# A change to a kernel

A Trainium2 kernel in Tile for eight cores. Each change is traced through the code before it is run; then its result is given, and at the end why.

## The inputs

From the reference program:

~~~python
kernel_name = 'mk_seq_preln_d1_jaxref_r8_8f780b'
~~~

The reference program's inputs, by name, type and shape, before any split over the cores:

~~~text
L0_attn_x: bfloat16 [4, 1024, 128]
L0_attn_ln_w: bfloat16 [128]
L0_attn_ln_b: bfloat16 [128]
L0_attn_wq: bfloat16 [16, 128, 8]
L0_attn_wk: bfloat16 [16, 128, 8]
L0_attn_wv: bfloat16 [16, 128, 8]
L0_attn_wo: bfloat16 [128, 128]
L0_ffn_rw: bfloat16 [8, 128]
L0_ffn_rb: bfloat16 [8]
L0_ffn_w1: bfloat16 [8, 128, 512]
L0_ffn_b1: bfloat16 [8, 512]
L0_ffn_w2: bfloat16 [8, 512, 128]
L0_ffn_b2: bfloat16 [8, 128]
L0_ffn_sw1: bfloat16 [128, 512]
L0_ffn_sb1: bfloat16 [512]
L0_ffn_sw2: bfloat16 [512, 128]
L0_ffn_sb2: bfloat16 [128]
~~~

## The kernel

This version passes the check below.

~~~python
from concourse import mybir, bass
F32 = mybir.dt.float32
BF = mybir.dt.bfloat16
H16 = mybir.dt.float16
U32 = mybir.dt.uint32
I32 = mybir.dt.int32
ACT = mybir.ActivationFunctionType
ALU = mybir.AluOpType
AX = mybir.AxisListType
ET = mybir.EngineType
EPS = 1e-5
CAP = 512.0
SC = 1.0 / (8.0 ** 0.5)
SLO, SHI = 1e-30, 1e30
PAY = 68
def input_shard_spec():
    return {"L0_attn_x": (("core_a", "core_b"), None, None)}
def kernel(tc, ins, outs):
    nc = tc.nc
    pid = nc.partition_id()
    par = pid % 2
    V, G, PE, S = nc.vector, nc.gpsimd, nc.tensor, nc.scalar
    with tc.tile_pool(name="sb", bufs=1) as sb, \
            tc.tile_pool(name="wk", bufs=2) as wk, \
            tc.tile_pool(name="pp", bufs=8) as ppool, \
            tc.tile_pool(name="ps", bufs=1, space=bass.MemoryType.PSUM) as ps:
        xd = ins["L0_attn_x"]
        x_k = sb.tile([128, 8, 128], BF, name="x_k")
        x_o = sb.tile([128, 4, 128], BF, name="x_o")
        x_rows = xd[0]
        x_par = x_rows.rearrange("(t p two) d -> two p t d", two=2, p=128)
        x_blk = x_rows.rearrange("(k p) d -> p k d", p=128)
        nc.sync.dma_start(out=x_k[:, 0:2], in_=x_blk[:, 0:2])
        nc.scalar.dma_start(out=x_k[:, 2:4], in_=x_blk[:, 2:4])
        lnwb = sb.tile([128, 2], BF, name="lnwb")
        nc.scalar.dma_start(out=lnwb[:, 0:1], in_=ins["L0_attn_ln_w"][:].rearrange("(p o) -> p o", o=1))
        nc.scalar.dma_start(out=lnwb[:, 1:2], in_=ins["L0_attn_ln_b"][:].rearrange("(p o) -> p o", o=1))
        wraw = {}
        for nm, eng in (("q", nc.sync), ("k", nc.sync), ("v", nc.scalar)):
            w = sb.tile([128, 16, 8], BF, name="wraw_" + nm)
            eng.dma_start(out=w[:], in_=ins["L0_attn_w" + nm][:].rearrange("h d e -> d h e"))
            wraw[nm] = w[:].rearrange("p h e -> p (h e)")
        nc.sync.dma_start(out=x_k[:, 4:8], in_=x_blk[:, 4:8])
        nc.sync.dma_start(out=x_o[:], in_=x_par[bass.ds(par, 1)].rearrange("o p t d -> p (o t) d"))
        wo_raw = sb.tile([128, 128], BF, name="wo_raw")
        nc.sync.dma_start(out=wo_raw[:], in_=ins["L0_attn_wo"][:])
        rw_raw = sb.tile([8, 128], BF, name="rw_raw")
        nc.sync.dma_start(out=rw_raw[:], in_=ins["L0_ffn_rw"][:])
        rb_bc = sb.tile([128, 8], BF, name="rb_bc")
        nc.sync.dma_start(out=rb_bc[:], in_=ins["L0_ffn_rb"][:].rearrange("(o e) -> o e", o=1).broadcast_to([128, 8]))
        w1r = sb.tile([128, 9, 512], BF, name="w1r")
        w1l = sb.tile([128, 9, 512], BF, name="w1l")
        b1r = sb.tile([9, 512], BF, name="b1r")
        w2r = sb.tile([128, 9, 4, 128], BF, name="w2r")
        b2bc = sb.tile([128, 9, 128], BF, name="b2bc")
        nc.sync.dma_start(out=w1r[:, 0:8, :], in_=ins["L0_ffn_w1"][:].rearrange("e d f -> d e f"))
        nc.sync.dma_start(out=w1l[:, 0:8, :], in_=ins["L0_ffn_w1"][:, 127:128, :].rearrange("e o f -> o e f").broadcast_to([128, 8, 512]))
        nc.sync.dma_start(out=w1r[:, 8, :], in_=ins["L0_ffn_sw1"][:])
        nc.sync.dma_start(out=w1l[:, 8, :], in_=ins["L0_ffn_sw1"][127:128, :].broadcast_to([128, 512]))
        nc.sync.dma_start(out=b1r[0:8, :], in_=ins["L0_ffn_b1"][:])
        nc.sync.dma_start(out=b1r[8:9, :], in_=ins["L0_ffn_sb1"][:].rearrange("(o f) -> o f", o=1))
        nc.sync.dma_start(out=w2r[:, 0:8], in_=ins["L0_ffn_w2"][:].rearrange("e (c p) d -> p e c d", c=4))
        nc.sync.dma_start(out=w2r[:, 8], in_=ins["L0_ffn_sw2"][:].rearrange("(c p) d -> p c d", c=4))
        nc.sync.dma_start(out=b2bc[:, 0:8], in_=ins["L0_ffn_b2"][:].rearrange("(o e) f -> o e f", o=1).broadcast_to([128, 8, 128]))
        nc.sync.dma_start(out=b2bc[:, 8], in_=ins["L0_ffn_sb2"][:].rearrange("(o f) -> o f", o=1).broadcast_to([128, 128]))
        mhalf = sb.tile([128, 4], F32, name="mhalf")
        jmp = sb.tile([128, 128], F32, name="jmp")
        bi = sb.tile([128, 16], F32, name="bi")
        mi = sb.tile([128, 64], F32, name="mi")
        iota8 = sb.tile([128, 8], F32, name="iota8")
        id16 = sb.tile([128, 128], H16, name="id16")
        bml = sb.tile([128, 16], F32, name="bml")
        bm = sb.tile([128, 16], H16, name="bm")
        BM = sb.tile([128, 16, 128], H16, name="BM")
        ln_wb = sb.tile([128, 2], F32, name="ln_wb")
        cm2 = sb.tile([128, 2, 64], BF, name="cm2")
        zz = sb.tile([128, 512], BF, name="zz")
        VA = sb.tile([128, 8, 16, 10], H16, name="VA")
        pz = [sb.tile([128, 16, 128], BF, name="pz%d" % i) for i in range(2)]
        m127 = sb.tile([128, 2], F32, name="m127")
        id32 = sb.tile([128, 128], F32, name="id32")
        strict_m1 = sb.tile([128, 128], BF, name="strict_m1")
        incl_m1 = sb.tile([128, 128], BF, name="incl_m1")
        avg = sb.tile([128, 128], BF, name="avg")
        onesb = sb.tile([128, 128], BF, name="onesb")
        smask = sb.tile([128, 8, 16], BF, name="smask")
        idb = sb.tile([128, 128], BF, name="idb")
        cmask = sb.tile([128, 64], BF, name="cmask")
        def consts_a():
            G.iota(bi[:], pattern=[[-8, 16]], base=0, channel_multiplier=1, allow_small_or_imprecise_dtypes=True)
            G.iota(jmp[:], pattern=[[1, 128]], base=0, channel_multiplier=-1, allow_small_or_imprecise_dtypes=True)
            G.iota(mi[:], pattern=[[2, 64]], base=0, channel_multiplier=-1, allow_small_or_imprecise_dtypes=True)
            G.iota(iota8[:], pattern=[[1, 8]], base=0, channel_multiplier=0, allow_small_or_imprecise_dtypes=True)
            V.memset(zz[:], 0.0)
            V.memset(mhalf[:], -0.5)
            V.memset(VA[:, :, :, 8:9], 1.0)
            V.tensor_single_scalar(bml[:], bi[:], 7.0, op=ALU.is_le)
            V.scalar_tensor_tensor(bm[:], bi[:], 0.0, bml[:], ALU.is_ge, ALU.mult)
            V.tensor_single_scalar(id16[:], jmp[:], 0.0, op=ALU.is_equal)
            V.tensor_copy(BM[:, 0:8], bm[:, 0:8].unsqueeze(2).broadcast_to([128, 8, 128]))
            G.memset(pz[0][:, :, 0:64], 0.0)
            G.memset(pz[1][:, :, 0:64], 0.0)
        def consts_b():
            V.tensor_single_scalar(cm2[:, 0, :], mi[:], 0.0, op=ALU.is_ge)
            V.tensor_single_scalar(cm2[:, 1, :], mi[:], -1.0, op=ALU.is_ge)
            V.tensor_copy(cmask[:], cm2[:, bass.ds(par, 1), :].rearrange("p o f -> p (o f)"))
            V.tensor_copy(idb[:], id16[:])
        def consts_c():
            V.tensor_copy(BM[:, 8:16], bm[:, 8:16].unsqueeze(2).broadcast_to([128, 8, 128]))
        def consts_e():
            V.tensor_single_scalar(m127[:, 1:2], jmp[:, 0:1], -126.5, op=ALU.is_le)
            V.tensor_single_scalar(m127[:, 0:1], jmp[:, 0:1], -126.5, op=ALU.is_ge)
            V.tensor_single_scalar(id32[:], jmp[:], 0.0, op=ALU.is_equal)
        def consts_f():
            G.tensor_scalar(strict_m1[:], jmp[:], 0.0, 1.0, ALU.is_gt, ALU.subtract)
            G.tensor_scalar(incl_m1[:], jmp[:], 0.0, 1.0, ALU.is_ge, ALU.subtract)
            G.memset(onesb[:], 1.0)
            G.memset(avg[:], 1.0 / 128.0)
            G.memset(smask[:], 1.0)
            G.memset(smask[:, :, 0:1], 0.0)
        KT = sb.tile([128, 1024], H16, name="KT")
        QBD = sb.tile([128, 4, 16, 128], H16, name="QBD")
        zx = sb.tile([128, 4, 128], F32, name="zx")
        x1 = sb.tile([128, 4, 128], F32, name="x1")
        uT = sb.tile([128, 512], H16, name="uT")
        mine = sb.tile([128, PAY], BF, name="mine")
        rwT = sb.tile([128, 8], F32, name="rwT")
        w1c = sb.tile([128, 9, 4, 128], H16, name="w1c")
        prepd = {}
        def prep_lnA(t):
            st = wk.tile([128, 2, 6], F32, name="st")
            mv = wk.tile([128, 2, 2], F32, name="mv")
            for i in range(2):
                V.bn_stats(st[:, i, :], x_k[:, 2 * t + i, :])
            for i in range(2):
                V.bn_aggr(mv[:, i, :], st[:, i, :])
            rs = wk.tile([128, 2], F32, name="rs")
            V.tensor_single_scalar(mv[:, :, 1], mv[:, :, 1], EPS * EPS / (1.0 + EPS), op=ALU.add)
            G.tensor_tensor(rs[:], mv[:, :, 1], mhalf[:, 0:2], ALU.pow)
            prepd[t] = (mv, rs)
        def prep_lnB(t):
            mv, rs = prepd[t]
            yn = wk.tile([128, 2, 128], H16, name="yn")
            for i in range(2):
                (V if t < 2 else G).tensor_scalar(yn[:, i], x_k[:, 2 * t + i, :], mv[:, i, 0:1], rs[:, i:i + 1], ALU.subtract, ALU.mult)
            prepd[t] = yn
        def prep_trP(t):
            yn = prepd[t]
            tp = ps.tile([128, 2, 128], H16, name="tp", tag="misc")
            for i in range(2):
                PE.transpose(tp[:, i, :], yn[:, i], id16[:])
            prepd[t] = tp
        def prep_trV(t):
            tp = prepd[t]
            yT = wk.tile([128, 2, 128], H16, name="yT")
            V.tensor_scalar(yT[:], tp[:], ln_wb[:, 0:1], ln_wb[:, 1:2], ALU.mult, ALU.add)
            prepd[t] = yT
        def prep_tr(t):
            prep_trP(t)
            prep_trV(t)
        def prep_q(t):
            prep_qP(t)
            prep_qV(t)
        def prep_qP(t):
            qp = ps.tile([128, 256], F32, name="qp", tag="misc")
            PE.matmul(qp[:], lhsT=wraw["q"], rhs=prepd[t][:].rearrange("p a b -> p (a b)"), start=True, stop=True)
            qts[t] = qp
        def prep_qV(t):
            qp = qts[t]
            QT = wk.tile([128, 128], H16, name="QT")
            V.tensor_copy(QT[:], qp[:].rearrange("p (i two) -> p two i", two=2)[:, bass.ds(par, 1), :].rearrange("p o i -> p (o i)"))
            qts[t] = QT
        def prep_k(t):
            kp = ps.tile([128, 256], F32, name="kp", tag="acc" if t == 0 else "misc")
            PE.matmul(kp[:], lhsT=wraw["k"], rhs=prepd[t][:].rearrange("p a b -> p (a b)"), start=True, stop=True)
            (S.copy if t == 0 else V.tensor_copy)(KT[:, t * 256:(t + 1) * 256], kp[:])
        qts = {}
        def qbd(t, h0, h1):
            V.tensor_tensor(QBD[:, t, h0:h1, :], qts[t][:].unsqueeze(1).broadcast_to([128, h1 - h0, 128]), BM[:, h0:h1, :], ALU.mult)
        def prep_v(t):
            yT = prepd[t]
            vp = ps.tile([128, 2, 128], F32, name="vp", tag="acc" if t == 0 else "misc")
            for j in range(2):
                PE.matmul(vp[:, j, :], lhsT=yT[:, j, :], rhs=wraw["v"], start=True, stop=True)
            V.tensor_copy(VA[:, 2 * t:2 * t + 2, :, 0:8], vp[:].rearrange("p j (h e) -> p j h e", e=8))
        ownd = {}
        def own_st(t):
            st = wk.tile([128, 2, 6], F32, name="st4")
            mv = sb.tile([128, 2, 2], F32, name="mv4_%d" % t)
            for i in range(2):
                V.bn_stats(st[:, i, :], x_o[:, t + i, :])
            for i in range(2):
                V.bn_aggr(mv[:, i, :], st[:, i, :])
            V.tensor_single_scalar(mv[:, :, 1], mv[:, :, 1], EPS, op=ALU.add)
            rs = sb.tile([128, 2], F32, name="rs4_%d" % t)
            G.tensor_tensor(rs[:], mv[:, :, 1], mhalf[:, 0:2], ALU.pow)
            for i in range(2):
                ownd[t + i] = (mv[:, i, 0:1], rs[:, i:i + 1])
        def own_zx(t):
            mu, rs = ownd[t]
            zt = wk.tile([128, 128], F32, name="zt")
            G.tensor_scalar(zt[:], x_o[:, t, :], mu, rs, ALU.subtract, ALU.mult)
            G.tensor_tensor(zx[:, t, :], zt[:], x_o[:, t, :], ALU.add)
        def rw_prep():
            rp = ps.tile([128, 8], BF, name="rp", tag="misc")
            PE.transpose(rp[:], rw_raw[:], idb[0:8, 0:8])
            V.tensor_copy(rwT[:], rp[:])
        b1h = sb.tile([9, 512], H16, name="b1h")
        def w1_prep(e):
            V.tensor_tensor(w1c[:, e].rearrange("p c f -> p (c f)"), w1r[:, e, :], w1l[:, e, :], ALU.subtract)
            if e == 0:
                G.tensor_copy(b1h[:], b1r[:])
            if e == 8:
                nc.sync.dma_start(out=w1c[127:128].rearrange("p e c f -> p e (c f)"), in_=b1h[:])
        units = []
        for t in range(4):
            diag = [(t, 2 * t, 0, False), (t, 2 * t, 1, False), (t, 2 * t + 1, 0, True)]
            old = [(t, kb, hg, False) for kb in range(2 * t) for hg in range(2)]
            units += old[:8] + diag + old[8:]
        def scores(u):
            t, kb, hg, half = u
            sc = ps.tile([128, 2, 512], F32, name="sc", tag="sc", bufs=3)
            for b_ in range(2):
                if half:
                    rhs = QBD[:, t, 8 * b_:8 * b_ + 8, 64:128]
                    o = sc[:, b_, :].rearrange("p (h q) -> p h q", q=64)
                else:
                    h0 = 8 * hg + 4 * b_
                    rhs = QBD[:, t, h0:h0 + 4, :]
                    o = sc[:, b_, :].rearrange("p (h q) -> p h q", q=128)
                PE.matmul(o, lhsT=KT[:, kb * 128:(kb + 1) * 128], rhs=rhs, start=True, stop=True)
            return sc
        def expo(u, sc):
            t, kb, hg, half = u
            p = ppool.tile([128, 1024], BF, name="p")
            S.activation(p[:], sc[:].rearrange("p a b -> p (a b)"), ACT.Exp, scale=SC)
            return p
        def mask(u, p):
            t, kb, hg, half = u
            if half:
                V.tensor_tensor(pz[t % 2][:, :, 64:128], p[:].rearrange("p (h q) -> p h q", q=64),
                                cmask[:].unsqueeze(1).broadcast_to([128, 16, 64]), ALU.mult)
                return pz[t % 2]
            if kb == 2 * t:
                pv = p[:].rearrange("p (h q) -> p h q", q=128)
                (V if hg == 0 and t > 0 else G).tensor_tensor(pv[:, :, 0:64], pv[:, :, 0:64], cmask[:].unsqueeze(1).broadcast_to([128, 8, 64]), ALU.mult)
            return p
        acc = {}
        def av(u, p):
            t, kb, hg, half = u
            if "a" not in acc:
                acc["a"] = ps.tile([128, 2, 16, 16], F32, name="acc", tag="acc")
            a = acc["a"]
            if t not in acc:
                acc[t] = True
                PE.matmul(a[:, t % 2].rearrange("p a b -> p (a b)"), lhsT=zz[:, 0:128], rhs=zz[:, 0:256], start=True, stop=False, skip_group_check=True)
            if half:
                for h in range(16):
                    PE.matmul(a[:, t % 2, h, 0:9], lhsT=p[:, h, :], rhs=VA[:, kb, h, 0:9], start=False, stop=False, skip_group_check=True)
            else:
                for k in range(8):
                    h = 8 * hg + k
                    PE.matmul(a[:, t % 2, h, 0:9], lhsT=p[:, k * 128:(k + 1) * 128], rhs=VA[:, kb, h, 0:9], start=False, stop=False, skip_group_check=True)
        pd = {}
        def post0(t):
            a = acc["a"]
            rec = wk.tile([128, 16], F32, name="rec")
            at = wk.tile([128, 16, 8], H16, name="at")
            if t < 3:
                aS = wk.tile([128, 16, 9], F32, name="aS")
                V.tensor_copy(aS[:], a[:, t % 2, :, 0:9])
                src = aS
            else:
                src = a[:, t % 2]
            V.reciprocal(rec[:], src[:, :, 8])
            V.tensor_tensor(at[:], src[:, :, 0:8], rec[:].unsqueeze(2).broadcast_to([128, 16, 8]), ALU.mult)
            pd[t] = at
            aSd[t] = rec
        aSd = {}
        def guard(t):
            rec = aSd[t]
            okl = wk.tile([128, 16], F32, name="okl")
            V.tensor_single_scalar(okl[:], rec[:], SLO, op=ALU.is_ge)
            ok = wk.tile([128, 16], F32, name="ok")
            V.scalar_tensor_tensor(ok[:], rec[:], SHI, okl[:], ALU.is_le, ALU.mult)
            with nc.allow_low_precision("counts up to 16 are exact in bf16"):
                V.tensor_reduce(mine[:, 64 + t:65 + t], ok[:], AX.X, ALU.add)
        def post1(t):
            at = pd[t]
            atp = ps.tile([128, 128], H16, name="atp", tag="misc")
            PE.transpose(atp[:], at[:].rearrange("p h e -> p (h e)"), id16[:])
            aT = wk.tile([128, 128], H16, name="aT")
            V.tensor_copy(aT[:], atp[:])
            pd[t] = aT
        def post2(t):
            aT = pd[t]
            op = ps.tile([128, 128], F32, name="op", tag="misc")
            PE.matmul(op[:], lhsT=aT[:], rhs=wo_raw[:], start=True, stop=True)
            V.tensor_tensor(x1[:, t, :], op[:], zx[:, t, :], ALU.add)
            st = wk.tile([128, 6], F32, name="st2")
            V.bn_stats(st[:], x1[:, t, :])
            mv = wk.tile([128, 2], F32, name="mv2")
            V.bn_aggr(mv[:], st[:])
            rs = wk.tile([128, 1], F32, name="rs2")
            V.tensor_single_scalar(mv[:, 1:2], mv[:, 1:2], EPS, op=ALU.add)
            G.tensor_tensor(rs[:], mv[:, 1:2], mhalf[:, 0:1], ALU.pow)
            pd[t] = (mv, rs)
        def post2b(t):
            mv, rs = pd[t]
            u = wk.tile([128, 128], F32, name="u")
            V.tensor_scalar(u[:], x1[:, t, :], mv[:, 0:1], rs[:], ALU.subtract, ALU.mult)
            pd[t] = u
        def post3(t):
            u = pd[t]
            up = ps.tile([128, 128], F32, name="up", tag="misc")
            PE.transpose(up[:], u[:], id32[:])
            u32 = wk.tile([128, 128], F32, name="u32")
            V.tensor_copy(u32[:], up[:])
            pd[t] = u32
        def post4(t):
            u32 = pd[t]
            lg = ps.tile([128, 8], F32, name="lg", tag="misc")
            PE.matmul(lg[:], lhsT=u32[:], rhs=rwT[:], start=True, stop=False)
            PE.matmul(lg[:], lhsT=id16[:], rhs=rb_bc[:], start=False, stop=True)
            mx = wk.tile([128, 8], F32, name="mx")
            V.max(mx[:], lg[:])
            ix = wk.tile([128, 8], U32, name="ix")
            V.max_index(ix[:], mx[:], lg[:])
            V.tensor_tensor(mine[:, 0:64].rearrange("p (s t e) -> p s t e", s=2, t=4)[:, :, t, :], iota8[:].unsqueeze(1).broadcast_to([128, 2, 8]),
                            ix[:, 0:2].unsqueeze(2).broadcast_to([128, 2, 8]), ALU.is_equal)
        def post5(t):
            V.tensor_scalar(uT[:, t * 128:(t + 1) * 128], pd[t][:], m127[:, 0:1], m127[:, 1:2], ALU.mult, ALU.add)
        with tc.manual_schedule():
            consts_a()
            wps = ps.tile([128, 2, 512], F32, name="wps", tag="sc", bufs=3)
            def warm(k, n=512):
                for _ in range(k):
                    PE.matmul(wps[:, 0, 0:n], lhsT=zz[:, 0:128], rhs=zz[:, 0:n], start=True, stop=True)
            warm(9)
            prep_lnA(0)
            prep_lnA(1)
            prep_lnB(0)
            prep_trP(0)
            consts_c()
            V.tensor_scalar(ln_wb[:, 0:1], lnwb[:, 0:1], (1.0 + EPS) ** -0.5, None, ALU.mult)
            V.tensor_copy(ln_wb[:, 1:2], lnwb[:, 1:2])
            prep_trV(0)
            warm(1)
            prep_lnB(1)
            prep_qP(0)
            prep_k(0)
            prep_qV(0)
            prep_trP(1)
            warm(1)
            qbd(0, 0, 4)
            qbd(0, 4, 8)
            scs = {0: scores(units[0])}
            prep_trV(1)
            qbd(0, 8, 16)
            prep_qP(1)
            scs[1] = scores(units[1])
            prep_qV(1)
            consts_b()
            prep_v(0)
            side = {}
            def at_iter(n, f, *a):
                side.setdefault(n, []).append((f, a))
            sched = [
                (0, qbd, 1, 0, 8),
                (1, qbd, 1, 8, 16), (1, prep_lnA, 2), (1, prep_k, 1),
                (2, prep_lnB, 2), (2, prep_v, 1),
                (3, prep_lnA, 3), (3, prep_lnB, 3),
                (4, own_st, 0),
                (5, own_zx, 0), (5, prep_tr, 2),
                (6, prep_q, 2), (6, post0, 0),
                (7, qbd, 2, 0, 8),
                (8, qbd, 2, 8, 16), (8, post1, 0),
                (9, consts_e), (9, rw_prep),
                (10, post2, 0),
                (11, w1_prep, 0), (11, prep_tr, 3), (11, own_zx, 1),
                (12, prep_k, 2), (12, post2b, 0),
                (13, post3, 0), (13, own_st, 2),
                (14, post0, 1), (14, prep_q, 3),
                (15, w1_prep, 1), (15, post4, 0), (15, consts_f),
                (16, post1, 1), (16, post5, 0), (16, w1_prep, 2),
                (17, qbd, 3, 0, 8), (17, prep_k, 3),
                (18, qbd, 3, 8, 16),
                (19, post2, 1), (19, guard, 0),
                (20, prep_v, 2),
                (21, w1_prep, 3), (21, prep_v, 3), (21, post2b, 1),
                (22, post3, 1), (22, w1_prep, 4),
                (23, w1_prep, 5), (23, own_zx, 2),
                (24, post4, 1), (24, w1_prep, 6),
                (25, post0, 2),
                (26, own_zx, 3), (26, post1, 2), (26, post5, 1),
                (27, post2, 2),
                (28, w1_prep, 7), (28, guard, 1),
                (29, post2b, 2),
                (30, w1_prep, 8), (30, post3, 2),
                (32, post4, 2),
                (33, post5, 2), (33, guard, 2),
            ]
            for it in sched:
                at_iter(it[0], it[1], *it[2:])
            N = len(units)
            LAG = 3
            ps_ = {}
            nav = 0
            for n, u in enumerate(units):
                p = expo(u, scs.pop(n))
                if n + 2 < N:
                    scs[n + 2] = scores(units[n + 2])
                for f, a in side.get(n, []):
                    f(*a)
                ps_[n] = (u, mask(u, p))
                for _ in range(2):
                    lag = min(LAG, max(1, N - n))
                    if nav in (3, 10, 21):
                        lag += 1
                    if nav <= n - lag:
                        av(*ps_.pop(nav))
                        nav += 1
            for n in range(nav, N):
                av(*ps_.pop(n))
            M = sb.tile([128, 4, 9], F32, name="M")
            ysb = {}
            hsd = {}
            def ffn_hA(e, cps=(0, 1)):
                if e not in hsd:
                    hsd[e] = wk.tile([128, 4, 384], BF, name="hs", bufs=5)
                hs = hsd[e]
                for cp in cps:
                    sc = ps.tile([128, 2, 512], F32, name="sc", tag="sc", bufs=3)
                    for c in range(2):
                        PE.matmul(sc[:, c, 0:384], lhsT=w1c[:, e, 2 * cp + c, :], rhs=uT[:, 0:384], start=True, stop=True)
                    S.activation(hs[:, 2 * cp:2 * cp + 2, :], sc[:, :, 0:384], ACT.Gelu)
            yps = {}
            def ymm(e, bias=False):
                hs = hsd.pop(e)
                y = ps.tile([128, 3, 128], F32, name="y", tag="misc" if e in (1, 5, 7) else "acc")
                if bias:
                    PE.matmul(y[:], lhsT=avg[:], rhs=b2bc[:, e].unsqueeze(1).broadcast_to([128, 3, 128]), start=True, stop=False, skip_group_check=True)
                for k in range(3):
                    for c in range(4):
                        PE.matmul(y[:, k, :], lhsT=hs[:, c, k * 128:(k + 1) * 128], rhs=w2r[:, e, c, :], start=(c == 0 and not bias), stop=(c == 3), skip_group_check=bias)
                yps[e] = y
            def yev(e, eng=V):
                yy = sb.tile([128, 3, 128], BF, name="ysb%d" % e)
                eng.tensor_tensor(yy[:], yps.pop(e)[:], b2bc[:, e].unsqueeze(1).broadcast_to([128, 3, 128]), ALU.add)
                ysb[e] = yy
            def comb01(e):
                for t in range(2):
                    V.scalar_tensor_tensor(x1[:, t, :], ysb[e][:, t, :], M[:, t, e:e + 1], x1[:, t, :], ALU.mult, ALU.add)
                mb = M[:, 2, e:e + 1].broadcast_to([128, 128])
                xt = wk.tile([128, 128], F32, name="xt")
                G.tensor_tensor(xt[:], ysb[e][:, 2, :], mb, ALU.mult)
                G.tensor_tensor(x1[:, 2, :], x1[:, 2, :], xt[:], ALU.add)
            ys = sb.tile([128, 4, 128], F32, name="ys")
            Mi = M[:].bitcast(U32)
            def combY(e):
                y = yps.pop(e)
                V.copy_predicated(ys[:, 0:3, :], Mi[:, 0:3, e:e + 1].broadcast_to([128, 3, 128]), y[:])
            every = sb.tile([128, 8, PAY], BF, name="every")
            al = [sb.tile([128, 8, 128], BF, name="all%d" % t) for t in range(4)]
            ccd = {}
            def exchange():
                cc = ccd["cc"]
                inc = cc.remote_dma_broadcast_einops(every[:], mine[:], remote_sem=cc.sems[4], repeat="R p f -> S p R f")
                cc.wait_inc(cc.sems[4], inc, acquire=[every[:]])
            odst = outs[0][:].rearrange("b (t p h) d -> t p b (h d)", t=4, h=2)
            outt = [sb.tile([128, 128], BF, name="out%d" % t) for t in range(4)]
            def send(t):
                cc = ccd["cc"]
                V.tensor_tensor(outt[t][:], x1[:, t, :], ys[:, t, :], ALU.add)
                inc = cc.remote_dma_broadcast_einops(al[t][:], outt[t][:], remote_sem=cc.sems[t], repeat="R p f -> S p R f")
                cc.wait_inc(cc.sems[t], inc, acquire=[al[t][:]])
                nc.sync.dma_start(out=odst[t], in_=al[t][:].rearrange("p (b h) d -> p b (h d)", h=2))
            evh = every[:].rearrange("p (b h) f -> p b h f", h=2)
            def Eh(k, h):
                return evh[:, :, h, 32 * k:32 * k + 32]
            E1 = every[:, :, 0:32]
            E2 = every[:, :, 32:64]
            rt = {}
            def te(x):
                return x.rearrange("p b (t e) -> p b t e", e=8)
            def prefix_a(A0, A1, key):
                s1 = wk.tile([128, 8, 16], BF, name="s1")
                V.tensor_tensor(s1[:].rearrange("p e (b t) -> p b t e", t=4), te(A0), te(A1), ALU.add)
                inc_ = wk.tile([128, 8, 16], BF, name="inc_")
                V.tensor_tensor_scan(inc_[:].rearrange("p e b -> p (e b)"), smask[:].rearrange("p e b -> p (e b)"),
                                     s1[:].rearrange("p e b -> p (e b)"), 0.0, ALU.mult, ALU.add)
                rt["s" + key] = (A0, A1, s1, inc_)
            def prefix_b(key, total):
                A0, A1, s1, inc_ = rt["s" + key]
                P = ps.tile([128, 33, 8], F32, name="P" + key, tag="misc")
                Pv = P[:, 0:32, :].rearrange("p (b h t) e -> p h b t e", b=4, h=2)
                s1v = s1[:].rearrange("p e (b t) -> p b t e", t=4)
                incv = inc_[:].rearrange("p e (b t) -> p b t e", t=4)
                def mm(out, lhsT, rhs, st):
                    PE.matmul(out, lhsT=lhsT, rhs=rhs, start=st, stop=False, skip_group_check=True)
                mm(Pv[:, 0], strict_m1[:], s1v, True)
                mm(Pv[:, 0], onesb[:], incv, False)
                mm(Pv[:, 1], onesb[:], incv, True)
                mm(Pv[:, 1], strict_m1[:], te(A1), False)
                mm(Pv[:, 1], incl_m1[:], te(A0), False)
                if total:
                    mm(P[:, 32, :], onesb[:], inc_[:, :, 15], True)
                rt["P" + key] = P
            def route1b():
                P1 = rt["P1"]
                ovE = wk.tile([128, 8, 32], BF, name="ovE")
                V.scalar_tensor_tensor(ovE[:], P1[:, 0:32, :].rearrange("p (r t) e -> p r (t e)", t=4), CAP, E1, ALU.is_ge, ALU.mult)
                ovf = sb.tile([128, 32], BF, name="ovf")
                with nc.allow_low_precision("sums of one-hots"):
                    V.tensor_reduce(ovf[:], ovE[:].rearrange("p r (t e) -> p (r t) e", e=8), AX.X, ALU.add)
                E2m = sb.tile([128, 8, 32], BF, name="E2m")
                V.tensor_tensor(te(E2m[:]), te(E2), ovf[:].rearrange("p (r t) -> p r t", t=4).unsqueeze(3).broadcast_to([128, 8, 4, 8]), ALU.mult)
                E2h = E2m[:].rearrange("p (b h) f -> p b h f", h=2)
                prefix_a(E2h[:, :, 0], E2h[:, :, 1], "2")
                used = sb.tile([128, 8], F32, name="used")
                V.tensor_single_scalar(used[:], P1[:, 32, :], CAP, op=ALU.min)
                kp = sb.tile([128, 4, 8], F32, name="kp")
                V.tensor_tensor(kp[:].rearrange("p t e -> p (t e)"), E1[:, bass.ds(pid, 1)].rearrange("p o f -> p (o f)"),
                                ovE[:, bass.ds(pid, 1)].rearrange("p o f -> p (o f)"), ALU.subtract)
                rt.update(ovf=ovf, used=used, E2m=E2m, kp=kp)
            def route2b():
                ovf, used, E2m, kp, P2 = rt["ovf"], rt["used"], rt["E2m"], rt["kp"], rt["P2"]
                ow = bass.ds(pid * 4, 4)
                e2o = E2m[:, bass.ds(pid, 1)].rearrange("p o (t e) -> p (o t) e", e=8)
                pu = wk.tile([128, 4, 8], F32, name="pu")
                V.tensor_tensor(pu[:], P2[:, ow, :], used[:].unsqueeze(1).broadcast_to([128, 4, 8]), ALU.add)
                V.tensor_tensor(pu[:], pu[:], e2o, ALU.mult)
                val = wk.tile([128, 4], F32, name="val")
                V.tensor_reduce(val[:], pu[:], AX.X, ALU.add)
                tk = wk.tile([128, 4], F32, name="tk")
                V.tensor_single_scalar(tk[:], val[:], CAP, op=ALU.is_lt)
                V.scalar_tensor_tensor(M[:, :, 8], val[:], CAP, ovf[:, ow], ALU.is_ge, ALU.mult)
                m2 = wk.tile([128, 4, 8], F32, name="m2")
                V.tensor_tensor(m2[:], e2o, tk[:].unsqueeze(2).broadcast_to([128, 4, 8]), ALU.mult)
                V.tensor_tensor(M[:, :, 0:8], m2[:], kp[:], ALU.add)
            hB = {}
            def ffn_hB(e):
                ne = min(2, 9 - e)
                sc = ps.tile([128, 2, 512], F32, name="sc", tag="sc", bufs=3)
                for k in range(ne):
                    for c in range(4):
                        PE.matmul(sc[:, k, c * 128:(c + 1) * 128], lhsT=w1c[:, e + k, c, :], rhs=uT[:, 384:512], start=True, stop=True)
                hs = wk.tile([128, 2, 4, 128], BF, name="hsB", bufs=5)
                S.activation(hs[:, 0:ne].rearrange("p a c f -> p a (c f)"), sc[:, 0:ne, :], ACT.Gelu)
                hB[e] = hs
            def ymmB(e):
                ne = min(2, 9 - e)
                y = ps.tile([128, 2, 128], F32, name="yB", tag=("acc", "misc")[(e // 2) % 2])
                hs = hB.pop(e)
                PE.matmul(y[:, 0:ne], lhsT=avg[:], rhs=b2bc[:, e:e + ne], start=True, stop=False, skip_group_check=True)
                for k in range(ne):
                    for c in range(4):
                        PE.matmul(y[:, k, :], lhsT=hs[:, k, c, :], rhs=w2r[:, e + k, c, :], start=False, stop=(c == 3), skip_group_check=True)
                for k in range(ne):
                    V.copy_predicated(ys[:, 3, :], Mi[:, 3, e + k:e + k + 1].broadcast_to([128, 128]), y[:, k, :])
            flag = sb.tile([1, 1], I32, name="flag")
            def unsafe_count():
                cnt = wk.tile([128, 1], F32, name="cnt")
                V.tensor_reduce(cnt[:], every[:, :, 64:68], AX.XY, ALU.add)
                bad = wk.tile([128, 1], BF, name="bad")
                V.tensor_single_scalar(bad[:], cnt[:], 511.5, op=ALU.is_lt)
                nb = ps.tile([1, 1], F32, name="nb", tag="misc")
                PE.matmul(nb[:], lhsT=bad[:], rhs=onesb[:, 0:1], start=True, stop=True)
                V.tensor_copy(flag[:], nb[:])
            def tail(slow):
                with tc.collective(replica_groups=[list(range(8))], shared_outs=[every[:]] + [a[:] for a in al], sems=5) as cc:
                    ccd["cc"] = cc
                    ffn_hA(0)
                    ffn_hA(1, (0,))
                    G.memset(ys[:], 0.0)
                    if not slow:
                        post0(3)
                    post1(3)
                    post2(3)
                    ffn_hA(1, (1,))
                    ffn_hA(2, (0,))
                    ymm(0)
                    ffn_hA(2, (1,))
                    if not slow:
                        guard(3)
                    post2b(3)
                    yev(0)
                    post3(3)
                    ffn_hA(3, (0,))
                    post4(3)
                    exchange()
                    post5(3)
                    ffn_hA(3, (1,))
                    ymm(1)
                    yev(1)
                    ffn_hA(4)
                    ymm(2)
                    ffn_hA(5)
                    prefix_a(Eh(0, 0), Eh(0, 1), "1")
                    yev(2)
                    prefix_b("1", True)
                    ffn_hA(6, (0,))
                    route1b()
                    ymm(3)
                    yev(3)
                    ffn_hA(6, (1,))
                    prefix_b("2", False)
                    route2b()
                    ffn_hA(7, (0,))
                    ymm(4)
                    yev(4)
                    ffn_hA(7, (1,))
                    ymm(5, True)
                    combY(5)
                    comb01(0)
                    ffn_hA(8)
                    ymm(6, True)
                    combY(6)
                    comb01(1)
                    ffn_hB(0)
                    ymm(7, True)
                    combY(7)
                    comb01(2)
                    ffn_hB(2)
                    ymm(8, True)
                    combY(8)
                    comb01(3)
                    comb01(4)
                    ffn_hB(4)
                    if not slow:
                        unsafe_count()
                    for t in range(3):
                        send(t)
                    ymmB(0)
                    ffn_hB(6)
                    ymmB(2)
                    ffn_hB(8)
                    for e in (4, 6, 8):
                        ymmB(e)
                    send(3)
            tail(False)
        n_unsafe = nc.values_load(flag[0:1, 0:1], min_val=0, max_val=128)
        with tc.If(n_unsafe > 0):
            ng2 = sb.tile([128, 2, 256], BF, name="ng2")
            qi = sb.tile([128, 256], F32, name="qi")
            G.iota(qi[:], pattern=[[1, 256]], base=0, channel_multiplier=-2, allow_small_or_imprecise_dtypes=True)
            V.tensor_scalar(ng2[:, 0, :], qi[:], 0.0, -1e30, ALU.is_gt, ALU.mult)
            V.tensor_scalar(ng2[:, 1, :], qi[:], 1.0, -1e30, ALU.is_gt, ALU.mult)
            ngq = sb.tile([128, 256], BF, name="ngq")
            V.tensor_copy(ngq[:], ng2[:, bass.ds(par, 1), :].rearrange("p o f -> p (o f)"))
            for t in range(4):
                nk = 2 * t + 2
                at = wk.tile([128, 16, 8], H16, name="at")
                for h in range(16):
                    sc = ps.tile([128, 2, 512], F32, name="sc", tag="sc", bufs=3)
                    for c in range((nk + 3) // 4):
                        w = min(512, nk * 128 - 512 * c)
                        PE.matmul(sc[:, c, 0:w], lhsT=QBD[:, t, h, :], rhs=KT[:, 512 * c:512 * c + w], start=True, stop=True)
                    scf = sc[:].rearrange("p a b -> p (a b)")
                    sS = wk.tile([128, 1024], F32, name="sS", bufs=1)
                    if t > 0:
                        V.tensor_copy(sS[:, 0:256 * t], scf[:, 0:256 * t])
                    V.tensor_tensor(sS[:, 256 * t:256 * t + 256], scf[:, 256 * t:256 * t + 256], ngq[:], ALU.add)
                    nm = wk.tile([128, 1], F32, name="nm")
                    V.tensor_reduce(nm[:], sS[:, 0:nk * 128], AX.X, ALU.max)
                    V.tensor_single_scalar(nm[:], nm[:], -SC, op=ALU.mult)
                    p = ppool.tile([128, 1024], BF, name="p")
                    S.activation(p[:, 0:nk * 128], sS[:, 0:nk * 128], ACT.Exp, bias=nm[:], scale=SC)
                    a = ps.tile([128, 16], F32, name="accs", tag="acc")
                    for kb in range(nk):
                        tp = ps.tile([128, 128], BF, name="tps", tag="misc")
                        PE.transpose(tp[:], p[:, kb * 128:(kb + 1) * 128], idb[:])
                        pT = wk.tile([128, 128], BF, name="pT")
                        V.tensor_copy(pT[:], tp[:])
                        PE.matmul(a[:, 0:9], lhsT=pT[:], rhs=VA[:, kb, h, 0:9], start=(kb == 0), stop=(kb == nk - 1))
                    rc = wk.tile([128, 1], F32, name="rc")
                    V.reciprocal(rc[:], a[:, 8:9])
                    V.tensor_scalar(at[:, h, :], a[:, 0:8], rc[:], None, ALU.mult)
                pd[t] = at
                if t < 3:
                    for f in (post1, post2, post2b, post3, post4, post5):
                        f(t)
            tail(True)
~~~

## The check

Each version is built for the chip and then run in the instruction-level simulator with its race detector on. The run must end, and the outputs must be finite and agree with the reference within bounds. A version can fail by a data race, a semaphore race, a deadlock, NaN or inf, wrong values, a read of memory that it has not written, or a refusal by the build. The simulator fills memory that was never written with NaN and refuses most reads of bytes that still belong to an earlier tile. Tile gives a tile its slot at its first write; tiles of one tag take their slots in the order in which the code first writes them, while other ready work may be reordered; a deadlock over slots is found when the kernel is built.

## Change 1, to the kernel above

~~~diff
--- before.py
+++ after.py
@@ -233,7 +233,7 @@
         def expo(u, sc):
             t, kb, hg, half = u
             p = ppool.tile([128, 1024], BF, name="p")
-            S.activation(p[:], sc[:].rearrange("p a b -> p (a b)"), ACT.Exp, scale=SC)
+            S.activation(p[:], sc[:].rearrange("p a b -> p (a b)"), ACT.Exp, scale=SC * 200.0)
             return p
         def mask(u, p):
             t, kb, hg, half = u
~~~

### Trace

1. The diff has one hunk, in `expo`: the immediate of `S.activation(p[:], ..., ACT.Exp, scale=SC)` becomes `SC * 200.0`. It reads an `sc` tile (tag "sc", two PSUM banks, three buffers) and writes a `p` tile, [128, 1024] BF, from a pool of eight. No shape, tag, semaphore, index or instruction count changes.

2. Is the operand legal? `SC` is 1/sqrt(8) = 0.35355, so the new scale is 70.71. The Trainium skill's ScalarE page says ACTIVATE computes func(scale * in + bias), with an immediate scale allowed. The build has nothing new to refuse, and the order of scores, exp, mask and accumulation is unchanged. Closed.

3. The trips over `units`: the counts per t are 3, 7, 11 and 15, so 36 in all. Unit 0 is (0, 0, 0, False), a middle one such as n = 10 starts t = 2, and the last is n = 35. Each calls `expo(u, scs.pop(n))` once, so every fast-path probability becomes exp(200 s), with s the proper scaled logit. No row maximum is subtracted here.

4. Could the factor cancel? `post0` divides by column 8 of the accumulator, the sum of the same exponentials, because `VA[:, :, :, 8:9]` holds 1.0. Division cancels a common factor in the result, but not a multiplier inside the exponent. The fast path therefore gives a softmax 200 times sharper, which is the wrong function.

5. Is the fast result the one kept? `guard(t)` tests `rec >= 1e-30` and `rec <= 1e30` per head and sums 16 flags into `mine[:, 64 + t]`. `unsafe_count` sums 8 cores times 4 tiles, 512 when all rows are safe, and flags below 511.5. Every core reads the same `every` payload, so `tc.If(n_unsafe > 0)` goes the same way on all eight.

6. What does the fallback rebuild? It multiplies `QBD` by `KT`, subtracts the row maximum through `nm`, and applies `scale=SC`, unchanged by the diff. It runs `post1` to `post5` for t = 0, 1, 2, and `tail(True)` runs them for t = 3. `x1`, `uT`, `mine[:, 0:64]`, `M` and the outputs are written again, and `ys` is cleared again. Stale fast values do not survive in these buffers. The fallback, once reached, looks able to give correct outputs.

7. When is it reached? A row sum above 1e30 needs 200 s above about 69, so s above about 0.35. fp32 and bf16 overflow past an exponent of about 88.7, so s above about 0.44. The window that trips the guard with finite values is narrow. If all logits stay below 0.35, the fallback is skipped and step 4's wrong values stand.

8. How large is s? `wraw` is a raw weight matrix, and its draw is hidden in `setup_float32`. For q and k entries near unit variance, a dot product over 8 elements times `SC` has a spread near 1, so 200 s has a spread near 200. For entries near 0.2, the spread of 200 s is near 10 and only the tail of millions of scores approaches 88. The printed lines do not settle this.

9. What follows an overflow? `p` holds inf. In `mask`, a masked future key that overflowed gives inf times the 0 in `cmask`, which is NaN. In `av`, inf enters the sum; `V.reciprocal` gives 0, and `src[:, :, 0:8]` times `rec` is inf times 0, NaN. This reaches `at`, then `post1`, `x1`, the router and the first `send`, all before `values_load`. `guard` would count such a row as unsafe, but only after the non-finite values have been formed and used. An objection only to final outputs would let the fallback erase them; an objection on the way stops earlier.

10. Weighing: layout, ordering and slots are untouched, so races and deadlocks are not expected. Three endings remain: small logits leave wrong values; the narrow finite window, or tolerance of intermediate infinities, leads to a pass through the fallback; ordinary logits overflow in `S.activation`. The last is met first in the program, at the exponential and the mask product, well before the fallback can run. Inf or NaN on the way is the leading forecast, with a repaired pass close behind.

Verdict before the run: it produces NaN or inf (chance of passing: 37 in 100).

### Result

The version produced NaN or inf.

~~~text
concourse.bass_interp.WorkerFailure: Worker process crashed during simulation: 1 (exit code 1), 2 (exit code 1), 3 (exit code 1), 4 (exit code 1), 5 (exit code 1), 6 (exit code 1), 7 (exit code 1), 8 (exit code 1)
Worker 1 raised bass_rust.NonfiniteError: dt.float32@sc_253_set:[[1024, 128], [1, 1024]]_acted has 49624 nonfinite elements, 37.860107421875%
(The other workers' errors are in this exception's `raised`, and on stderr.)
~~~

## Trying a fix

Step 9 found it: worker 1's 49624 nonfinite elements in `sc_253_set` are 37.86 percent of the 128 x 1024 output of one `Exp` in `expo`. The exponent must be bounded on both sides before `Exp`, since an underflowed row sum makes `V.reciprocal` infinite, while `guard` still fires.

~~~diff
--- before.py
+++ after.py
@@ -234,5 +234,7 @@
             t, kb, hg, half = u
             p = ppool.tile([128, 1024], BF, name="p")
-            S.activation(p[:], sc[:].rearrange("p a b -> p (a b)"), ACT.Exp, scale=SC * 200.0)
+            sq = wk.tile([128, 1024], F32, name="sq")
+            V.tensor_scalar(sq[:], sc[:].rearrange("p a b -> p (a b)"), 75.0 / (SC * 200.0), -75.0 / (SC * 200.0), ALU.min, ALU.max)
+            S.activation(p[:], sq[:], ACT.Exp, scale=SC * 200.0)
             return p
         def mask(u, p):
~~~

Exponents stay within 75 either way: terms reach 3.7e32, sums of 1024 about 3.8e35, and reciprocals stay finite. Saturated rows still cross 1e30, so `guard` sends all cores to the fallback, which recomputes with `scale=SC`. `sq` adds 8 KiB per partition, which should fit. The main risk is the fallback with its second collective, which may now run for the first time. Chance of passing: 80 in 100.

The patched version passed the check.

The run confirms finite intermediates and right outputs, not on a chip. The patch cures the overflow but gives up part of the change: scaled logits beyond 0.375 either way tie. It reports no branch; the right outputs imply the fallback. "Saturated rows still cross 1e30" is false at the low end: a row whose visible keys are all at the floor has a `rec` above 1e30 only if those keys number at most about 373. One flagged row suffices. Neither bound was tested alone.

## Why change 1 failed

The deciding rule comes from the message: the check refuses an inf in an activation's result, here that of `Exp`, before `mask`, `guard` or the fallback can act. The passing kernel was protected by `scale=SC`, under which a scaled logit would have to exceed about 88.7. On a chip an inf row sum would give a reciprocal of 0, below `SLO`, and the fallback would be expected to give the right outputs; there only the checker objects. The clamp makes the fast path's values finite, but it does not make them right: the outputs still come from the fallback.

The trace in hindsight. The forecast was right, and step 9 decided it. Its open question, whether inf on the way is tolerated, is settled: it is not. Step 8 rested on the hidden draw; the message settles that the logits are large enough.

Step 7 is false in "If all logits stay below 0.35, the fallback is skipped". `guard` also requires `rec <= 1e30`, so a row whose visible logits all lie well below -0.35 has a sum under 1e-30 and is flagged. A sum over many keys can also pass 1e30 with each logit somewhat below 0.35.

The finite window of step 7, which step 10 repeats, therefore leaves out a low side: it counts only sums above 1e30. That side has a limit as well, since a row sum that underflows to 0 makes `V.reciprocal` infinite.

To carry over. When the scale inside an `Exp` without row-maximum subtraction changes, divide about 88.7 by the new factor and compare it with the likely logits. A later guard and fallback do not help if the check stops on inf at the exponential itself.
